# A change to a kernel

A Trainium2 kernel in Tile for eight cores. Each change is traced through the code before it is run; then its result is given, and at the end why.

## The inputs

From the reference program:

~~~python
kernel_name = 'mk_adj_preln_d4_adj_r2_6e7de7'
~~~

The reference program's inputs, by name, type and shape, before any split over the cores:

~~~text
x: bfloat16 [1354, 256]
adj: bfloat16 [1354, 1354]
L0_gnn_t: bfloat16 [1]
L0_gnn_weight: bfloat16 [256, 256]
L1_gnn_W1: bfloat16 [256, 64]
L1_gnn_W2: bfloat16 [64, 64]
L1_gnn_W3: bfloat16 [256, 64]
L1_gnn_U1: bfloat16 [2, 256, 256]
L1_gnn_U2: bfloat16 [2, 256, 256]
L1_gnn_U3: bfloat16 [2, 256, 256]
L1_gnn_gamma: bfloat16 [256]
L1_gnn_beta: bfloat16 [256]
L2_gnn_Wq: bfloat16 [256, 2048]
L2_gnn_Wk: bfloat16 [256, 2048]
L2_gnn_Wv: bfloat16 [256, 2048]
L2_gnn_Wout: bfloat16 [2048, 256]
L3_gnn_W_sa: bfloat16 [256, 256]
L3_gnn_a_sa: bfloat16 [1, 512]
L3_gnn_W_gcnb: bfloat16 [256, 256]
L3_gnn_b_gcnb: bfloat16 [256]
L3_gnn_Wa: bfloat16 [1, 512]
L3_gnn_ba: bfloat16 [1]
L3_gnn_Wb: bfloat16 [1, 512]
L3_gnn_bb: bfloat16 [1]
~~~

## The kernel

This version passes the check below.

~~~python
from concourse import bass, mybir
BF = mybir.dt.bfloat16
F32 = mybir.dt.float32
I16 = mybir.dt.int16
A = mybir.AluOpType
ACT = mybir.ActivationFunctionType
AX = mybir.AxisListType
GROUPS = [list(range(8))]
N, D, H, W, B = 1354, 256, 88, 176, 11
NS = 8 * W
PADQ, PADV = 72, 16
MID = 2.0 ** -6
STARTS = [168 * c + (c + 1) // 4 for c in range(8)]
def input_shard_spec():
    return {}
def kernel(tc, ins, outs):
    nc = tc.nc
    pid = nc.partition_id()
    row0 = pid * 168 + (pid + 1) // 4
    off = pid * 10 - ((pid + 1) // 4) * 8
    V, S, G, T = nc.vector, nc.scalar, nc.gpsimd, nc.tensor
    stack = []
    def enter(cm):
        stack.append(cm)
        return cm.__enter__()
    def leave():
        stack.pop().__exit__(None, None, None)
    sb = enter(tc.sbuf_pool(name="sb", bufs=1))
    wk = enter(tc.sbuf_pool(name="wk", bufs=2))
    dr = enter(tc.tile_pool(name="dr", bufs=1, space=bass.MemoryType.DRAM))
    p1 = enter(tc.tile_pool(name="p1", bufs=1, reuse_waits="tile"))
    ps = enter(tc.psum_pool(name="psA", bufs=1))
    mbufs = 4
    def bank(dt=F32, tag="m", bufs=None):
        bufs = bufs or mbufs
        return ps.tile([128, 512 if dt == F32 else 1024], dt, name=tag + ("b" if dt == BF else ""), tag=tag, bufs=bufs)
    adj = ins["adj"]
    xo = sb.tile([H, 2, D], BF, name="xo")
    nc.sync.dma_start(out=xo[:], in_=ins["x"][bass.ds(row0, W), :].rearrange("(h p) d -> p h d", h=2))
    adjc = p1.tile([H, 2, N], BF, name="adjc")
    nc.sync.dma_start(out=adjc[:], in_=adj[bass.ds(row0, W), :].rearrange("(h p) c -> p h c", h=2))
    w0 = p1.tile([128, 2, D], BF, name="w0")
    nc.sync.dma_start(out=w0[:], in_=ins["L0_gnn_weight"].rearrange("(k p) c -> p k c", p=128))
    tsb = p1.tile([128, 1], BF, name="tsb")
    nc.sync.dma_start(out=tsb[:], in_=ins["L0_gnn_t"][:].partition_broadcast(128))
    w1 = p1.tile([128, 2, 64], BF, name="w1")
    w3 = p1.tile([128, 2, 64], BF, name="w3")
    w2 = p1.tile([64, 64], BF, name="w2")
    nc.sync.dma_start(out=w1[:], in_=ins["L1_gnn_W1"].rearrange("(k p) c -> p k c", p=128))
    nc.sync.dma_start(out=w3[:], in_=ins["L1_gnn_W3"].rearrange("(k p) c -> p k c", p=128))
    nc.sync.dma_start(out=w2[:], in_=ins["L1_gnn_W2"][:, :])
    bulk = []
    def load(dst, src):
        bulk.append(nc.sync.dma_start(out=dst, in_=src))
    us = [p1.tile([128, 2, 2, D], BF, name="u" + nm) for nm in ("U1", "U2", "U3")]
    gam = p1.tile([H, D], BF, name="gam")
    bet = p1.tile([H, D], BF, name="bet")
    acol = p1.tile([128, 11, W], BF, name="acol")
    wq = sb.tile([128, 2, 2048], BF, name="wq")
    wkk = sb.tile([128, 2, 2048], BF, name="wkk")
    wv = sb.tile([128, 2, 2048], BF, name="wv")
    wout = sb.tile([128, 16, D], BF, name="wout")
    adjf = sb.tile([128, 11, N], BF, name="adjf")
    wsa = sb.tile([128, 2, D], BF, name="wsa")
    asa = sb.tile([128, 2, 2], BF, name="asa")
    wg = sb.tile([128, 2, D + 2], BF, name="wg")
    wab2 = sb.tile([128, 2, 2], BF, name="wab2")
    bab = sb.tile([H, 2], BF, name="bab")
    bgb = sb.tile([H, D], BF, name="bgb")
    def bulk_loads():
        load(acol[:, 0:10, :], adj[0:1280, bass.ds(row0, W)].rearrange("(t p) c -> p t c", p=128))
        load(acol[0:74, 10, :], adj[1280:1354, bass.ds(row0, W)])
        for u, nm in zip(us, ("U1", "U2", "U3")):
            load(u[:], ins["L1_gnn_" + nm].rearrange("s (k p) c -> p s k c", p=128))
        load(adjf[:, 0:5, :], adj[0:640, :].rearrange("(t p) c -> p t c", p=128))
        load(adjf[:, 5:10, :], adj[640:1280, :].rearrange("(t p) c -> p t c", p=128))
        load(adjf[0:74, 10, :], adj[1280:1354, :])
        load(gam[:], ins["L1_gnn_gamma"][:].partition_broadcast(H))
        load(bet[:], ins["L1_gnn_beta"][:].partition_broadcast(H))
        load(wkk[:], ins["L2_gnn_Wk"].rearrange("(k p) c -> p k c", p=128))
        load(wq[:], ins["L2_gnn_Wq"].rearrange("(k p) c -> p k c", p=128))
        load(wv[:], ins["L2_gnn_Wv"].rearrange("(k p) c -> p k c", p=128))
        load(wout[:], ins["L2_gnn_Wout"].rearrange("(k p) c -> p k c", p=128))
        load(wsa[:], ins["L3_gnn_W_sa"].rearrange("(k p) c -> p k c", p=128))
        for lr in range(2):
            for k in range(2):
                load(asa[:, k, lr:lr + 1], ins["L3_gnn_a_sa"][0:1, 256 * lr + 128 * k:256 * lr + 128 * k + 128].rearrange("o p -> p o"))
        load(wg[:, :, 0:D], ins["L3_gnn_W_gcnb"].rearrange("(k p) c -> p k c", p=128))
        for j, nm in enumerate(("L3_gnn_Wa", "L3_gnn_Wb")):
            for k in range(2):
                load(wg[:, k, D + j:D + j + 1], ins[nm][0:1, 128 * k:128 * k + 128].rearrange("o p -> p o"))
                load(wab2[:, k, j:j + 1], ins[nm][0:1, 256 + 128 * k:256 + 128 * k + 128].rearrange("o p -> p o"))
        load(bab[:, 0:1], ins["L3_gnn_ba"][:].partition_broadcast(H))
        load(bab[:, 1:2], ins["L3_gnn_bb"][:].partition_broadcast(H))
        load(bgb[:], ins["L3_gnn_b_gcnb"][:].partition_broadcast(H))
    half = sb.tile([128, 2], F32, name="half")
    V.memset(half[:], -0.5)
    idf = sb.tile([128, 128], F32, name="idf")
    V.memset(idf[:], 0.0)
    G.affine_select(out=idf[:], in_=idf[:], compare_op=A.not_equal, fill=1.0, base=0, pattern=[[-1, 128]], channel_multiplier=1)
    idb = sb.tile([128, 128], BF, name="idb")
    ones = sb.tile([128, 128], BF, name="ones")
    xall = [p1.tile([128, B, D + 2], BF, name=f"xall{s}") for s in range(2)]
    ktall = [p1.tile([67, NS], BF, name=f"ktall{s}") for s in range(2)]
    qt = [p1.tile([67, W], BF, name=f"qt{s}") for s in range(2)]
    hml = p1.tile([H, 2, 3], BF, name="hml")
    bits = p1.tile([H, 11, 128], BF, name="bits")
    def later_constants():
        V.memset(ones[:], 1.0)
        for s in range(2):
            V.memset(xall[s][:, :, D:D + 1], 1.0)
            V.memset(ktall[s][64:67, :], 1.0)
            V.memset(ktall[s][64:65, :], 0.0)
            for R in range(7):
                V.memset(ktall[s][64:65, 616 + H * R + STARTS[R + 1] - STARTS[R]:792 + H * R], -30000.0)
            V.memset(qt[s][64:67, :], 0.0)
            V.memset(qt[s][64:65, :], 1.0)
        V.memset(hml[:], 1.0)
        for m in range(11):
            V.memset(bits[:, m, :], float(2 ** m))
    def broadcasts(*trip):
        with tc.collective(replica_groups=GROUPS, shared_outs=[t[0] for t in trip], sems=len(trip)) as cc:
            for sem, (dst, src, pat) in zip(cc.sems, trip):
                n = cc.remote_dma_broadcast_einops(dst, src, remote_sem=sem, repeat=pat, **({"sizes": {"b": B}} if "(a b)" in pat else {"sizes": {"h": 2}} if "(h c)" in pat else {}))
                cc.wait_inc(sem, n, acquire=[dst])
    def rows(dst, src):
        return [(dst[64 * h:64 * h + 64], src[:, h, :], "R (a b) d -> S (R a) b d") for h in range(2)]
    def stats(src):
        bs = wk.tile([H, 2, 6], F32, name="bs")
        mv = wk.tile([H, 2, 2], F32, name="mv")
        ve = wk.tile([H, 2], F32, name="ve")
        rs = wk.tile([H, 2], F32, name="rs")
        for h in range(2):
            V.bn_stats(out=bs[:, h, :], in_=src[:, h, :])
        for h in range(2):
            V.bn_aggr(out=mv[:, h, :], in_=bs[:, h, :])
        V.tensor_scalar(ve[:], mv[:, :, 1], 1e-5, None, op0=A.add)
        G.tensor_tensor(rs[:], ve[:], half[0:H, :], op=A.pow)
        return mv, rs
    def ln_relu(src, dst, f32=None):
        mv, rs = stats(src)
        t = f32 if f32 is not None else wk.tile([H, 2, D], BF, name="lnt")
        for h in range(2):
            V.tensor_scalar(t[:, h, :], src[:, h, :], mv[:, h, 0:1], rs[:, h:h + 1], op0=A.subtract, op1=A.mult)
        if f32 is not None:
            V.tensor_scalar(f32[:], f32[:], 0.0, None, op0=A.max)
            V.tensor_copy(dst, f32[:])
        else:
            V.tensor_scalar(dst, t[:], 0.0, None, op0=A.max)
    def transpose_rows(src, dst, dt=BF, idn=None, evac=None, p=None):
        nk = dst.shape[1]
        p = p or bank(dt)
        pv = p[:, 0:nk * W].rearrange("p (k h r) -> p k h r", k=nk, h=2)
        for h in range(2):
            for k in range(nk):
                T.transpose(pv[:, k, h, :], src[:, h, 128 * k:128 * k + 128], (idn or idb)[0:H, 0:H])
        (evac or V.tensor_copy)(dst, p[:, 0:nk * W].rearrange("p (k r) -> p k r", k=nk))
    h0 = p1.tile([H, 2, D], BF, name="h0")
    ln_relu(xo, h0[:])
    h0all = p1.tile([128, B, D], BF, name="h0all")
    broadcasts(*rows(h0all, h0))
    V.tensor_copy(idb[:], idf[:])
    later_constants()
    adjw = p1.tile([H, 2, 2, 8, H], BF, name="adjw")
    V.memset(adjw[:, :, 1, 0:7, 80:H], 0.0)
    for k in range(2):
        n = 80 if k else H
        V.tensor_copy(adjw[:, :, k, 0:3, 0:n], adjc[:, :, 0:504].rearrange("p h (r i) -> p h r i", r=3)[:, :, :, H * k:H * k + n])
        V.tensor_copy(adjw[:, :, k, 3:7, 0:n], adjc[:, :, 505:1177].rearrange("p h (r i) -> p h r i", r=4)[:, :, :, H * k:H * k + n])
        V.tensor_copy(adjw[:, :, k, 7, :], adjc[:, :, 1178 + H * k:1266 + H * k])
    V.tensor_copy(adjw[:, :, 1, 2, 80:81], adjc[:, :, 504:505])
    V.tensor_copy(adjw[:, :, 1, 6, 80:81], adjc[:, :, 1177:1178])
    adjT = sb.tile([128, B, W], BF, name="adjT")
    for g in range(3):
        nb = min(4, B - 4 * g)
        p = bank(BF)
        for q in range(nb):
            for h in range(2):
                T.transpose(p[:, W * q + H * h:W * q + H * h + H], adjw[:, h, :, :, :].rearrange("p k r i -> p (k r i)")[:, 4 * g + q::B], idb[0:H, 0:H])
        (S.copy if g == 1 else V.tensor_copy)(adjT[:, 4 * g:4 * g + nb, :].rearrange("p b r -> p (b r)"), p[:, 0:W * nb])
    tsf = p1.tile([128, 2], F32, name="tsf")
    V.tensor_copy(tsf[:, 0:1], tsb[:])
    V.tensor_scalar(tsf[:, 1:2], tsf[:, 0:1], -1.0, 1.0, op0=A.mult, op1=A.add)
    h0T = p1.tile([128, 2, W], BF, name="h0T")
    transpose_rows(h0, h0T[:], evac=lambda o, i: V.tensor_scalar(o, i, tsf[:, 1:2], None, op0=A.mult))
    w1T = p1.tile([64, 2, 128], BF, name="w1T")
    p = bank(BF)
    for k in range(2):
        T.transpose(p[0:64, 128 * k:128 * k + 128], w1[:, k, :], idb[:])
    S.copy(w1T[:].rearrange("p a b -> p (a b)"), p[0:64, 0:256])
    w12 = p1.tile([128, 2, 64], BF, name="w12")
    p = bank()
    for k in range(2):
        T.matmul(p[:, 64 * k:64 * k + 64], lhsT=w1T[:, k, :], rhs=w2[:], start=True, stop=True)
    S.copy(w12[:].rearrange("p a b -> p (a b)"), p[:, 0:128])
    aggT = p1.tile([128, 2, W], BF, name="aggT")
    p = bank()
    for dch in range(2):
        for b in range(B):
            T.matmul(p[:, W * dch:W * dch + W], lhsT=h0all[:, b, 128 * dch:128 * dch + 128], rhs=adjT[:, b, :], start=b == 0, stop=b == B - 1)
    V.scalar_tensor_tensor(aggT[:], p[:, 0:2 * W].rearrange("p (k r) -> p k r", k=2), tsf[:, 0:1], h0T[:], op0=A.mult, op1=A.add)
    x1 = sb.tile([H, 2, D], F32, name="x1")
    p = bank()
    for h in range(2):
        for k in range(2):
            T.matmul(p[0:H, D * h:D * h + D], lhsT=aggT[:, k, H * h:H * h + H], rhs=w0[:, k, :], start=k == 0, stop=k == 1)
    V.tensor_tensor(x1[:].rearrange("p h d -> p (h d)"), p[0:H, :], xo[:].rearrange("p h d -> p (h d)"), op=A.add)
    own = [p1.tile([H, 2, D], BF, name=f"xa{s}") for s in range(3)]
    ln_relu(x1, own[0][:])
    xfb = [p1.tile([H, 2, 2 * D], BF, name=f"xfb{s}") for s in range(2)]
    xfball = p1.tile([128, B, 2 * D], BF, name="xfball")
    rfb = p1.tile([H, 2, 2], F32, name="rfb")
    zp = None
    ET = p1.tile([128, B, W], BF, name="ET")
    mk = [p1.tile([128, B, H], BF, name=f"mk{h}") for h in range(2)]
    thr = [p1.tile([128, H], BF, name=f"thr{h}") for h in range(2)]
    first = None
    def z_terms(lhs, u, s, n0, nn):
        for h in range(2):
            for k in range(2):
                T.matmul(zp[h][0:H, 0:D], lhsT=lhs[:, k, H * h:H * h + H], rhs=u[:, s, k, :], start=n0 + k == 0, stop=n0 + k == nn - 1)
    def bias_piece(k, after):
        t, c0 = k // 2, 677 * (k % 2)
        n = min(128, N - 128 * t)
        mb = p1.tile([128, 677], BF, name="mb_", bufs=4)
        i = V.tensor_scalar(mb[0:n, :], adjf[0:n, t, c0:c0 + 677], 0.0, -5e5, op0=A.is_equal, op1=A.mult)
        order(i, after)
        G.tensor_tensor(adjf[0:n, t, c0:c0 + 677], adjf[0:n, t, c0:c0 + 677], mb[0:n, :], op=A.add)
    def order(i, after, cls="NoSync"):
        tc.add_manual_dep(i.ins, after.ins.name, mybir.DependencyInfo(getattr(mybir.DependencyClass, cls), mybir.DependencyReason.DATA), reason="placement")
    for s in range(2):
        xT = p1.tile([128, 2, W], BF, name=f"xT{s}")
        transpose_rows(own[s], xT[:])
        p = bank()
        for k in range(2):
            T.matmul(p[0:64, 0:W], lhsT=w3[:, k, :], rhs=xT[:, k, :], start=k == 0, stop=k == 1)
        kown = p1.tile([64, W], BF, name=f"kown{s}")
        V.tensor_copy(kown[:], p[0:64, 0:W])
        broadcasts((ktall[s][0:64, :].rearrange("p (h r c) -> p h r c", h=2, r=8), kown[:], "R p (h c) -> S p h R c"), *rows(xall[s][:, :, 0:D], own[s]))
        p = bank()
        for k in range(2):
            T.matmul(p[0:64, 0:W], lhsT=w12[:, k, :], rhs=xT[:, k, :], start=k == 0, stop=k == 1)
        S.copy(qt[s][0:64, :], p[0:64, 0:W])
        nm3 = p1.tile([H, 2, 3], F32, name=f"nm3{s}")
        nmx = p1.tile([H, 2], F32, name=f"nmx{s}")
        p = None
        for h in range(2):
            for c in range(3):
                c1 = min(NS, 512 * c + 512)
                L = bank()
                T.matmul(L[0:H, 0:c1 - 512 * c], lhsT=qt[s][:, H * h:H * h + H], rhs=ktall[s][:, 512 * c:c1], start=True, stop=True)
                r = V.tensor_reduce(nm3[:, h, c:c + 1], L[0:H, 0:c1 - 512 * c], axis=AX.X, op=A.max)
                first = first or r
            V.tensor_reduce(nmx[:, h:h + 1], nm3[:, h, :], axis=AX.X, op=A.max, negate=True)
            V.tensor_copy(hml[:, h, 1:2], nmx[:, h:h + 1])
            V.tensor_tensor(hml[:, h, 2:3], nmx[:, h:h + 1], hml[:, h, 1:2], op=A.subtract)
            p = bank(tag="q0", bufs=1)
            T.matmul(p[64:67, 0:H], lhsT=hml[:, h, :], rhs=idb[0:H, 0:H], start=True, stop=True)
            V.tensor_copy(qt[s][64:67, H * h:H * h + H], p[64:67, 0:H])
        if s == 0:
            bulk_loads()
            for i in bulk:
                tc.add_manual_dep(i.ins, first.ins.name, mybir.DependencyInfo(mybir.DependencyClass.Sync, mybir.DependencyReason.DATA), reason="bulk loads after the first gathers")
        for g in range(6):
            nb = min(2, B - 2 * g)
            p = bank()
            for q in range(nb):
                T.matmul(p[:, W * q:W * q + W], lhsT=ktall[s][:, 2 * g + q::B], rhs=qt[s][:], start=True, stop=True)
            S.activation(ET[:, 2 * g:2 * g + nb, :].rearrange("p b r -> p (b r)"), p[:, 0:W * nb], ACT.Exp)
        goal = p1.tile([H, 2], F32, name=f"goal{s}")
        for h in range(2):
            p = bank(tag=f"q{h}", bufs=1)
            for b in range(B):
                T.matmul(p[0:H, 0:1], lhsT=ET[:, b, H * h:H * h + H], rhs=ones[:, 0:1], start=b == 0, stop=b == B - 1)
            V.tensor_scalar(goal[:, h:h + 1], p[0:H, 0:1], 0.9, None, op0=A.mult)
        for h in range(2):
            V.memset(thr[h][:], MID)
        for m in range(10, -1, -1):
            for h in range(2):
                e = ET[:, :, H * h:H * h + H]
                i = V.tensor_tensor(mk[h][:], e, thr[h][:].unsqueeze(1).to_broadcast([128, B, H]), op=A.is_gt)
                if h == 0:
                    bias_piece(11 * s + 10 - m, i)
                p = bank(tag=f"q{h}", bufs=1)
                for b in range(B):
                    T.matmul(p[0:H, 0:H], lhsT=ET[:, b, H * h:H * h + H], rhs=mk[h][:, b, :], start=b == 0, stop=b == B - 1)
                dg = wk.tile([H, H], BF, name="dg")
                V.scalar_tensor_tensor(dg[:], p[0:H, 0:H], goal[:, h:h + 1], idb[0:H, 0:H], op0=A.is_ge, op1=A.mult)
                T.matmul(p[:, 256:256 + H], lhsT=bits[:, m, :], rhs=dg[:], start=True, stop=True)
                ti = thr[h][:].bitcast(I16)
                V.scalar_tensor_tensor(ti, p[:, 256:256 + H], float(-(2 ** (m - 1)) if m else -1), ti, op0=A.add, op1=A.add)
        for h in range(2):
            e = ET[:, :, H * h:H * h + H]
            V.tensor_tensor(mk[h][:], e, thr[h][:].unsqueeze(1).to_broadcast([128, B, H]), op=A.is_gt)
            V.tensor_tensor(mk[h][:], mk[h][:], e, op=A.mult)
        if s == 0:
            p = bank(tag="z0", bufs=1)
            for h in range(2):
                for t in range(11):
                    kk = min(128, N - 128 * t)
                    T.matmul(p[0:H, h:h + 1], lhsT=acol[0:kk, t, H * h:H * h + H], rhs=ones[0:kk, 0:1], start=t == 0, stop=t == 10)
            V.tensor_copy(rfb[:, :, 1], p[0:H, 0:2])
            for h in range(2):
                p = bank(tag="z1", bufs=1)
                for b in range(B):
                    T.matmul(p[0:H, 0:D + 1], lhsT=adjT[:, b, H * h:H * h + H], rhs=xall[0][:, b, 0:D + 1], start=b == 0, stop=b == B - 1)
                V.tensor_copy(rfb[:, h, 0:1], p[0:H, D:D + 1])
                V.tensor_scalar(rfb[:, h, :], rfb[:, h, :], 1.0, 1e-12, op0=A.add, op1=A.max)
                V.reciprocal(rfb[:, h, :], rfb[:, h, :])
                y = wk.tile([H, D], F32, name="y")
                V.tensor_tensor(y[:], p[0:H, 0:D], own[0][:, h, :], op=A.add)
                for q in range(2):
                    S.activation(xfb[0][:, h, D * q:D * q + D], y[:], ACT.Copy, scale=rfb[:, h, q:q + 1])
            broadcasts(*rows(xfball, xfb[0]))
        else:
            for h in range(2):
                p = bank(tag=f"z{h}", bufs=1)
                for b in range(B):
                    T.matmul(p[0:H, :], lhsT=adjT[:, b, H * h:H * h + H], rhs=xfball[:, b, :], start=b == 0, stop=b == B - 1)
                y2 = wk.tile([H, 2 * D], F32, name="y2")
                V.tensor_tensor(y2[:], p[0:H, :], xfb[0][:, h, :], op=A.add)
                for q in range(2):
                    S.activation(xfb[1][:, h, D * q:D * q + D], y2[:, D * q:D * q + D], ACT.Copy, scale=rfb[:, h, q:q + 1])
            fT = [p1.tile([128, 4, W], BF, name=f"fT{i}") for i in range(2)]
            for i in range(2):
                transpose_rows(xfb[i], fT[i][:], evac=S.copy, p=bank(BF, tag="z0", bufs=1))
            zp = [bank(tag=f"z{h}", bufs=1) for h in range(2)]
            n = 0
            for i in range(2):
                for q in range(2):
                    z_terms(fT[i][:, 2 * q:2 * q + 2, :], us[q], i, n, 12)
                    n += 2
            z_terms(xT[:], us[2], 0, n, 12)
        for h in range(2):
            p = bank()
            for b in range(B):
                T.matmul(p[0:H, 0:D + 1], lhsT=mk[h][:, b, :], rhs=xall[s][:, b, 0:D + 1], start=b == 0, stop=b == B - 1)
            rc = wk.tile([H, 1], F32, name="rc")
            V.reciprocal(rc[:], p[0:H, D:D + 1])
            if h:
                S.activation(own[s + 1][:, h, :], p[0:H, 0:D], ACT.Copy, scale=rc[:])
            else:
                V.tensor_scalar(own[s + 1][:, h, :], p[0:H, 0:D], rc[:], None, op0=A.mult)
    aT = p1.tile([128, 2, W], BF, name="aT")
    transpose_rows(own[2], aT[:])
    z_terms(aT[:], us[2], 1, 10, 12)
    y1 = p1.tile([H, 2, D], F32, name="y1")
    for h in range(2):
        V.tensor_tensor(y1[:, h, :], zp[h][0:H, 0:D], own[0][:, h, :], op=A.add)
    mv, rs = stats(y1)
    x2 = sb.tile([H, 2, D], F32, name="x2")
    xb = p1.tile([H, 2, D], F32, name="xb")
    V.tensor_tensor(xb[:], x1[:], bet[:].unsqueeze(1).to_broadcast([H, 2, D]), op=A.add)
    for h in range(2):
        V.tensor_scalar(x2[:, h, :], y1[:, h, :], mv[:, h, 0:1], rs[:, h:h + 1], op0=A.subtract, op1=A.mult)
    V.tensor_tensor(x2[:], x2[:], gam[:].unsqueeze(1).to_broadcast([H, 2, D]), op=A.mult)
    V.tensor_tensor(x2[:], x2[:], xb[:], op=A.add)
    leave()
    leave()
    p2 = enter(tc.tile_pool(name="p2", bufs=1, reuse_waits="tile"))
    ps = enter(tc.psum_pool(name="psB", bufs=1))
    mbufs = 8
    h2 = p2.tile([H, 2, D], BF, name="h2")
    ln_relu(x2, h2[:])
    h2T = p2.tile([128, 2, W], BF, name="h2T")
    transpose_rows(h2, h2T[:])
    qT = p2.tile([128, 2, 1496], BF, name="qT")
    kT = p2.tile([128, 2, 1496], BF, name="kT")
    vloc = p2.tile([H, 2, 2048], BF, name="vloc")
    ev = 0
    for dst, w, sc in ((kT, wkk, 1.0), (qT, wq, 1.0 / 32)):
        for dch in range(2):
            for c0 in range(0, 8, 2):
                p = bank()
                for ci in range(2):
                    col = (c0 + ci) * 256 + 128 * dch
                    for k in range(2):
                        T.matmul(p[:, W * ci:W * ci + W], lhsT=w[:, k, col:col + 128], rhs=h2T[:, k, :], start=k == 0, stop=k == 1)
                o = dst[:, dch, bass.ds(PADQ - off, NS)].rearrange("p (r c) -> p c r", c=8)[:, c0:c0 + 2, :]
                i = p[:, 0:2 * W].rearrange("p (c r) -> p c r", c=2)
                ev += 1
                if ev % 2:
                    V.tensor_scalar(o, i, sc, None, op0=A.mult)
                else:
                    S.activation(o, i, ACT.Copy, scale=sc)
    for h in range(2):
        for c in range(4):
            p = bank()
            for k in range(2):
                T.matmul(p[0:H, :], lhsT=h2T[:, k, H * h:H * h + H], rhs=wv[:, k, 512 * c:512 * c + 512], start=k == 0, stop=k == 1)
            (V.tensor_copy if c % 2 else S.copy)(vloc[:, h, 512 * c:512 * c + 512], p[0:H, :])
    vd = dr.tile([PADV + NS + 64, D], BF, name="vd")
    nc.sync.dma_start(out=vd[PADV:PADV + NS, :].rearrange("(h p c) d -> p h (c d)", h=2, p=H), in_=vloc[:])
    vt = p2.tile([128, 11, D], BF, name="vt")
    nc.sync.dma_start(out=vt[:, 0:10, :], in_=vd[bass.ds(off + PADV, 1280), :].rearrange("(t p) d -> p t d", p=128))
    nc.sync.dma_start(out=vt[0:74, 10, :], in_=vd[bass.ds(off + PADV + 1280, 74), :])
    leave()
    ps = enter(tc.psum_pool(name="psC", bufs=1))
    a2a = p2.tile([128, 8, 2, W], BF, name="a2a")
    rmx = p2.tile([128, 11], F32, name="rmx")
    rsm = p2.tile([128, 11], F32, name="rsm")
    def av(t, n, AT):
        o = ps.tile([128, 2, 128], F32, name="O", tag="O", bufs=2)
        for dch in range(2):
            for k in range(11):
                kk = min(128, N - 128 * k)
                T.matmul(o[:, dch, 0:n], lhsT=vt[0:kk, k, 128 * dch:128 * dch + 128], rhs=AT[0:kk, k, 0:n], start=k == 0, stop=k == 10)
        for c in range(8):
            lo, hi = max(STARTS[c], 128 * t), min(STARTS[c] + W, 128 * t + n)
            if lo < hi:
                (V.tensor_copy if c % 2 else S.copy)(a2a[:, c, :, lo - STARTS[c]:hi - STARTS[c]], o[:, :, lo - 128 * t:hi - 128 * t])
    pend = None
    for t in range(11):
        n = min(128, N - 128 * t)
        L = ps.tile([128, 1536], F32, name="LB", tag="L")
        for c0 in range(0, N, 512):
            c1 = min(N, c0 + 512)
            for k in range(2):
                T.matmul(L[0:n, c0:c1], lhsT=qT[:, k, PADQ + 128 * t:PADQ + 128 * t + n], rhs=kT[:, k, PADQ + c0:PADQ + c1], start=k == 0, stop=k == 1)
        lb = p2.tile([128, N], F32, name="lb", bufs=2)
        V.tensor_tensor_reduce(lb[0:n, :], L[0:n, 0:N], adjf[0:n, t, :], 2.0, -3e38, op0=A.add, op1=A.max, accum_out=rmx[0:n, t:t + 1])
        nm = wk.tile([128, 1], F32, name="nm")
        V.tensor_scalar(nm[0:n, :], rmx[0:n, t:t + 1], -1.0, None, op0=A.mult)
        e = p2.tile([128, N], BF, name="e", bufs=2)
        S.activation(e[0:n, :], lb[0:n, :], ACT.Exp, bias=nm[0:n, :], scale=1.0, accum_out=rsm[0:n, t:t + 1])
        sc = wk.tile([128, 1], F32, name="sc")
        V.reciprocal(sc[0:n, :], rsm[0:n, t:t + 1])
        V.scalar_tensor_tensor(sc[0:n, :], rmx[0:n, t:t + 1], -5e5, sc[0:n, :], op0=A.is_gt, op1=A.mult)
        en = p2.tile([128, N], BF, name="en", bufs=2)
        V.tensor_scalar(en[0:n, :], e[0:n, :], sc[0:n, :], None, op0=A.mult)
        AT = p2.tile([128, 11, 128], BF, name="AT", bufs=2)
        for g in range(2):
            nb = 7 if g == 0 else 4
            p = ps.tile([128, 1024], BF, name="tp", tag="T", bufs=3)
            for q in range(nb):
                k = 7 * g + q
                kk = min(128, N - 128 * k)
                T.transpose(p[0:kk, 128 * q:128 * q + n], en[0:n, 128 * k:128 * k + kk], idb[0:n, 0:n])
            pv = p[:].rearrange("p (t r) -> p t r", t=8)
            if g == 0:
                S.copy(AT[:, 0:7, 0:n], pv[:, 0:7, 0:n])
            else:
                V.tensor_copy(AT[:, 7:10, 0:n], pv[:, 0:3, 0:n])
                V.tensor_copy(AT[0:74, 10, 0:n], pv[0:74, 3, 0:n])
        if pend:
            av(*pend)
        pend = (t, n, AT)
    av(*pend)
    leave()
    hall = p2.tile([128, 8, 2, W], BF, name="hall")
    with tc.collective(replica_groups=GROUPS, shared_outs=[hall[:]], sems=1) as cc:
        (recv,) = cc.sems
        n = cc.remote_dma_broadcast_einops(hall[:].rearrange("p s k r -> p s (k r)"), a2a[:].rearrange("p s k r -> p s (k r)"), remote_sem=recv, rearrange="R p S f -> S p R f")
        cc.wait_inc(recv, n, acquire=[hall[:]])
    ps = enter(tc.psum_pool(name="psD", bufs=1))
    wsaT = sb.tile([128, 2, D], BF, name="wsaT")
    p = bank(BF)
    for ko in range(2):
        for kd in range(2):
            T.transpose(p[:, 256 * ko + 128 * kd:256 * ko + 128 * kd + 128], wsa[:, kd, 128 * ko:128 * ko + 128], idb[:])
    S.copy(wsaT[:].rearrange("p a b -> p (a b)"), p[:, 0:512])
    vecs = sb.tile([128, 2, 4], F32, name="vecs")
    p = bank()
    for kd in range(2):
        for ko in range(2):
            T.matmul(p[:, 2 * kd:2 * kd + 2], lhsT=wsaT[:, ko, 128 * kd:128 * kd + 128], rhs=asa[:, ko, :], start=ko == 0, stop=ko == 1)
    V.tensor_copy(vecs[:, :, 0:2], p[:, 0:4].rearrange("p (a b) -> p a b", a=2))
    V.tensor_copy(vecs[:, :, 2:4], wab2[:])
    slrep = sb.tile([128, 2, 128], F32, name="slrep")
    onesf = sb.tile([128, 128], F32, name="onesf")
    V.memset(onesf[:], 1.0)
    for k in range(2):
        V.tensor_scalar(slrep[:, k, :], onesf[:], vecs[:, k, 0:1], None, op0=A.mult)
    m01 = sb.tile([128, B, W], BF, name="m01")
    V.tensor_scalar(m01[:], adjT[:], 0.0, None, op0=A.not_equal)
    x3 = sb.tile([H, 2, D], F32, name="x3")
    for h in range(2):
        p = bank()
        for k in range(16):
            T.matmul(p[0:H, 0:D], lhsT=hall[:, k // 2, k % 2, H * h:H * h + H], rhs=wout[:, k, :], start=k == 0, stop=k == 15)
        V.tensor_tensor(x3[:, h, :], p[0:H, 0:D], x2[:, h, :], op=A.add)
    leave()
    leave()
    p3 = enter(tc.tile_pool(name="p3", bufs=1, reuse_waits="tile"))
    ps = enter(tc.psum_pool(name="psE", bufs=1))
    ea = p3.tile([128, B, 2, W], BF, name="ea")
    V.tensor_copy(ea[:, :, 1, :], adjT[:])
    h3f = p3.tile([H, 2, D], F32, name="h3f")
    g3w = p3.tile([H, 2, D // 2 + 1], F32, name="g3w")
    g3 = g3w[:].bitcast(BF)
    ln_relu(x3, g3[:, :, 0:D], f32=h3f)
    h3T = p3.tile([128, 2, W], F32, name="h3T")
    transpose_rows(h3f, h3T[:], dt=F32, idn=idf)
    own4 = sb.tile([H, 2, 4], F32, name="own4")
    p = bank()
    for h in range(2):
        for k in range(2):
            T.matmul(p[0:H, 4 * h:4 * h + 4], lhsT=h3T[:, k, H * h:H * h + H], rhs=vecs[:, k, :], start=k == 0, stop=k == 1)
    V.tensor_copy(g3w[:, :, D // 2:], p[0:H, 0:8].rearrange("p (a b) -> p a b", a=2)[:, :, 1:2])
    V.tensor_copy(own4[:], p[0:H, 0:8].rearrange("p (a b) -> p a b", a=2))
    g3wall = p3.tile([128, B, D // 2 + 1], F32, name="g3wall")
    g3all = g3wall[:].bitcast(BF)
    broadcasts(*rows(g3wall, g3w))
    slB = p3.tile([128, W], F32, name="slB")
    p = bank()
    for k in range(2):
        T.matmul(p[:, 0:W], lhsT=slrep[:, k, :], rhs=h3T[:, k, :], start=k == 0, stop=k == 1)
    V.tensor_copy(slB[:], p[:, 0:W])
    for b0, b1 in ((0, 3), (3, 7), (7, 11)):
        nb = b1 - b0
        sc_ = p3.tile([128, 4, W], F32, name="scr", bufs=2)
        V.tensor_tensor(sc_[:, 0:nb, :], slB[:].unsqueeze(1).to_broadcast([128, nb, W]), g3wall[:, b0:b1, D // 2].unsqueeze(2).to_broadcast([128, nb, W]), op=A.add)
        V.scalar_tensor_tensor(sc_[:, 0:nb, :], sc_[:, 0:nb, :], 0.01, sc_[:, 0:nb, :], op0=A.mult, op1=A.max)
        eb = p3.tile([128, 4, W], BF, name="eb", bufs=2)
        S.activation(eb[:, 0:nb, :], sc_[:, 0:nb, :], ACT.Exp, scale=-1.0)
        V.tensor_tensor(ea[:, b0:b1, 0, :], eb[:, 0:nb, :], m01[:, b0:b1, :], op=A.mult)
    pe = [bank() for _ in range(2)]
    ehT = p3.tile([128, 2, 2, W], BF, name="ehT")
    pes = bank()
    for b in range(B):
        for dch in range(2):
            T.matmul(pe[dch][:, 0:2 * W], lhsT=g3all[:, b, 128 * dch:128 * dch + 128], rhs=ea[:, b, :, :].rearrange("p a r -> p (a r)"), start=b == 0, stop=b == B - 1)
    for h in range(2):
        for b in range(B):
            T.matmul(pes[0:H, h:h + 1], lhsT=ea[:, b, 0, H * h:H * h + H], rhs=ones[:, 0:1], start=b == 0, stop=b == B - 1)
    V.tensor_copy(ehT[:, 0, :, :].rearrange("p a r -> p (a r)"), pe[0][:, 0:2 * W])
    S.copy(ehT[:, 1, :, :].rearrange("p a r -> p (a r)"), pe[1][:, 0:2 * W])
    esr = sb.tile([H, 2], F32, name="esr")
    V.tensor_scalar(esr[:], pes[0:H, 0:2], 1e-5, None, op0=A.add)
    V.reciprocal(esr[:], esr[:])
    bsum = sb.tile([H, 2, 2], F32, name="bsum")
    V.tensor_tensor(bsum[:], own4[:, :, 2:4], bab[:].unsqueeze(1).to_broadcast([H, 2, 2]), op=A.add)
    ob = p3.tile([H, 2, D], BF, name="ob")
    for h in range(2):
        pa = bank()
        pb = bank()
        for k in range(2):
            T.matmul(pb[0:H, 0:D + 2], lhsT=ehT[:, k, 1, H * h:H * h + H], rhs=wg[:, k, :], start=k == 0, stop=k == 1)
        for k in range(2):
            T.matmul(pa[0:H, 0:D], lhsT=ehT[:, k, 0, H * h:H * h + H], rhs=wsa[:, k, :], start=k == 0, stop=k == 1)
        at = wk.tile([H, 2], F32, name="at")
        V.tensor_tensor(at[:], pb[0:H, D:D + 2], bsum[:, h, :], op=A.add)
        S.activation(at[:], at[:], ACT.Tanh, scale=0.5)
        V.tensor_scalar(at[:], at[:], 0.5, 0.5, op0=A.mult, op1=A.add)
        V.tensor_tensor(at[:, 0:1], at[:, 0:1], esr[:, h:h + 1], op=A.mult)
        zb = wk.tile([H, D], F32, name="zb")
        V.tensor_tensor(zb[:], pb[0:H, 0:D], bgb[:], op=A.add)
        V.tensor_scalar(zb[:], zb[:], at[:, 1:2], None, op0=A.mult)
        V.scalar_tensor_tensor(zb[:], pa[0:H, 0:D], at[:, 0:1], zb[:], op0=A.mult, op1=A.add)
        S.activation(zb[:], zb[:], ACT.Tanh, scale=0.5)
        V.tensor_scalar(zb[:], zb[:], 0.5, 0.5, op0=A.mult, op1=A.add)
        V.tensor_tensor(ob[:, h, :], zb[:], x3[:, h, :], op=A.add)
    oall = p3.tile([H, 8, 2, D], BF, name="oall")
    broadcasts((oall[:], ob[:], "R p h d -> S p R h d"))
    leave()
    out = outs[0]
    for c in range(8):
        s0 = STARTS[c]
        m = (STARTS[c + 1] if c < 7 else N) - s0 - H
        nc.sync.dma_start(out=out[s0:s0 + H, :], in_=oall[:, c, 0, :])
        nc.scalar.dma_start(out=out[s0 + H:s0 + H + m, :], in_=oall[0:m, c, 1, :])
    while stack:
        leave()
~~~

## The check

Each version is built for the chip and then run in the instruction-level simulator with its race detector on. The run must end, and the outputs must be finite and agree with the reference within bounds. A version can fail by a data race, a semaphore race, a deadlock, NaN or inf, wrong values, a read of memory that it has not written, or a refusal by the build. The simulator fills memory that was never written with NaN and refuses most reads of bytes that still belong to an earlier tile. Tile gives a tile its slot at its first write; tiles of one tag take their slots in the order in which the code first writes them, while other ready work may be reordered; a deadlock over slots is found when the kernel is built.

## Change 1, to the kernel above

~~~diff
--- before.py
+++ after.py
@@ -10,6 +10,7 @@
 NS = 8 * W
 PADQ, PADV = 72, 16
 MID = 2.0 ** -6
+PARTS = [(0, 60), (60, 60), (120, 56)]
 STARTS = [168 * c + (c + 1) // 4 for c in range(8)]
 def input_shard_spec():
     return {}
@@ -30,7 +31,7 @@
     dr = enter(tc.tile_pool(name="dr", bufs=1, space=bass.MemoryType.DRAM))
     p1 = enter(tc.tile_pool(name="p1", bufs=1, reuse_waits="tile"))
     ps = enter(tc.psum_pool(name="psA", bufs=1))
-    mbufs = 4
+    mbufs = 3
     def bank(dt=F32, tag="m", bufs=None):
         bufs = bufs or mbufs
         return ps.tile([128, 512 if dt == F32 else 1024], dt, name=tag + ("b" if dt == BF else ""), tag=tag, bufs=bufs)
@@ -106,18 +107,27 @@
     hml = p1.tile([H, 2, 3], BF, name="hml")
     bits = p1.tile([H, 11, 128], BF, name="bits")
     def later_constants():
-        V.memset(ones[:], 1.0)
+        def mset(ap, v):
+            order(V.memset(ap, v), ln0)
+        order(V.tensor_copy(idb[:], idf[:]), ln0)
         for s in range(2):
-            V.memset(xall[s][:, :, D:D + 1], 1.0)
-            V.memset(ktall[s][64:67, :], 1.0)
-            V.memset(ktall[s][64:65, :], 0.0)
-            for R in range(7):
-                V.memset(ktall[s][64:65, 616 + H * R + STARTS[R + 1] - STARTS[R]:792 + H * R], -30000.0)
-            V.memset(qt[s][64:67, :], 0.0)
-            V.memset(qt[s][64:65, :], 1.0)
-        V.memset(hml[:], 1.0)
+            mset(xall[s][:, :, D:D + 1], 1.0)
+            mset(qt[s][64:67, :], 0.0)
+            mset(qt[s][64:65, :], 1.0)
+        mset(ones[:], 1.0)
+        mset(hml[:], 1.0)
         for m in range(11):
-            V.memset(bits[:, m, :], float(2 ** m))
+            mset(bits[:, m, :], float(2 ** m))
+    for s in range(2):
+        G.memset(ktall[s][64:67, :], 1.0)
+        G.memset(ktall[s][64:65, :], 0.0)
+        for h, R0, n in ((1, 0, 2), (1, 3, 3)):
+            c0 = 704 + H * R0 + 80
+            G.memset(ktall[s][64:65, 704:NS].rearrange("p (r c) -> p r c", r=8)[:, R0:R0 + n, 80:H], -30000.0)
+        for R in (2, 6):
+            G.memset(ktall[s][64:65, 704 + H * R + 81:704 + H * R + H], -30000.0)
+    def order(i, after, cls="NoSync"):
+        tc.add_manual_dep(i.ins, after.ins.name, mybir.DependencyInfo(getattr(mybir.DependencyClass, cls), mybir.DependencyReason.DATA), reason="placement")
     def broadcasts(*trip):
         with tc.collective(replica_groups=GROUPS, shared_outs=[t[0] for t in trip], sems=len(trip)) as cc:
             for sem, (dst, src, pat) in zip(cc.sems, trip):
@@ -139,27 +149,30 @@
         return mv, rs
     def ln_relu(src, dst, f32=None):
         mv, rs = stats(src)
-        t = f32 if f32 is not None else wk.tile([H, 2, D], BF, name="lnt")
+        c = wk.tile([H, 2, D], F32, name="lnt")
         for h in range(2):
-            V.tensor_scalar(t[:, h, :], src[:, h, :], mv[:, h, 0:1], rs[:, h:h + 1], op0=A.subtract, op1=A.mult)
+            V.tensor_scalar(c[:, h, :], src[:, h, :], mv[:, h, 0:1], 0.0, op0=A.subtract, op1=A.max)
+        t = f32[:] if f32 is not None else dst
+        i = V.tensor_scalar(t[:, 0, :], c[:, 0, :], rs[:, 0:1], None, op0=A.mult)
+        S.activation(t[:, 1, :], c[:, 1, :], ACT.Copy, scale=rs[:, 1:2])
         if f32 is not None:
-            V.tensor_scalar(f32[:], f32[:], 0.0, None, op0=A.max)
-            V.tensor_copy(dst, f32[:])
-        else:
-            V.tensor_scalar(dst, t[:], 0.0, None, op0=A.max)
-    def transpose_rows(src, dst, dt=BF, idn=None, evac=None, p=None):
+            i = V.tensor_copy(dst[:, 0, :], t[:, 0, :])
+            S.copy(dst[:, 1, :], t[:, 1, :])
+        return i
+    def transpose_rows(src, dst, dt=BF, idn=None, evac=None, p=None, after=None):
         nk = dst.shape[1]
         p = p or bank(dt)
         pv = p[:, 0:nk * W].rearrange("p (k h r) -> p k h r", k=nk, h=2)
         for h in range(2):
             for k in range(nk):
-                T.transpose(pv[:, k, h, :], src[:, h, 128 * k:128 * k + 128], (idn or idb)[0:H, 0:H])
+                i = T.transpose(pv[:, k, h, :], src[:, h, 128 * k:128 * k + 128], (idn or idb)[0:H, 0:H])
+                if after is not None:
+                    order(i, after)
         (evac or V.tensor_copy)(dst, p[:, 0:nk * W].rearrange("p (k r) -> p k r", k=nk))
     h0 = p1.tile([H, 2, D], BF, name="h0")
-    ln_relu(xo, h0[:])
+    ln0 = ln_relu(xo, h0[:])
     h0all = p1.tile([128, B, D], BF, name="h0all")
     broadcasts(*rows(h0all, h0))
-    V.tensor_copy(idb[:], idf[:])
     later_constants()
     adjw = p1.tile([H, 2, 2, 8, H], BF, name="adjw")
     V.memset(adjw[:, :, 1, 0:7, 80:H], 0.0)
@@ -212,22 +225,23 @@
     rfb = p1.tile([H, 2, 2], F32, name="rfb")
     zp = None
     ET = p1.tile([128, B, W], BF, name="ET")
-    mk = [p1.tile([128, B, H], BF, name=f"mk{h}") for h in range(2)]
-    thr = [p1.tile([128, H], BF, name=f"thr{h}") for h in range(2)]
+    Em = p1.tile([128, B, W], BF, name="Em")
+    mk = [p1.tile([128, B, n], BF, name=f"mk{g}") for g, (_, n) in enumerate(PARTS)]
+    thr = [p1.tile([128, n], BF, name=f"thr{g}") for g, (_, n) in enumerate(PARTS)]
     first = None
     def z_terms(lhs, u, s, n0, nn):
         for h in range(2):
             for k in range(2):
-                T.matmul(zp[h][0:H, 0:D], lhsT=lhs[:, k, H * h:H * h + H], rhs=u[:, s, k, :], start=n0 + k == 0, stop=n0 + k == nn - 1)
+                i = T.matmul(zp[h][0:H, 0:D], lhsT=lhs[:, k, H * h:H * h + H], rhs=u[:, s, k, :], start=n0 + k == 0, stop=n0 + k == nn - 1)
+                if n0 + k == 0:
+                    order(i, lt)
     def bias_piece(k, after):
         t, c0 = k // 2, 677 * (k % 2)
         n = min(128, N - 128 * t)
         mb = p1.tile([128, 677], BF, name="mb_", bufs=4)
-        i = V.tensor_scalar(mb[0:n, :], adjf[0:n, t, c0:c0 + 677], 0.0, -5e5, op0=A.is_equal, op1=A.mult)
-        order(i, after)
-        G.tensor_tensor(adjf[0:n, t, c0:c0 + 677], adjf[0:n, t, c0:c0 + 677], mb[0:n, :], op=A.add)
-    def order(i, after, cls="NoSync"):
-        tc.add_manual_dep(i.ins, after.ins.name, mybir.DependencyInfo(getattr(mybir.DependencyClass, cls), mybir.DependencyReason.DATA), reason="placement")
+        order(S.activation(mb[0:n, :], adjf[0:n, t, c0:c0 + 677], ACT.Sign), after, "Sync")
+        S.activation(mb[0:n, :], mb[0:n, :], ACT.Square, scale=512.0)
+        G.scalar_tensor_tensor(adjf[0:n, t, c0:c0 + 677], mb[0:n, :], -262144.0, adjf[0:n, t, c0:c0 + 677], op0=A.add, op1=A.add)
     for s in range(2):
         xT = p1.tile([128, 2, W], BF, name=f"xT{s}")
         transpose_rows(own[s], xT[:])
@@ -265,34 +279,62 @@
             nb = min(2, B - 2 * g)
             p = bank()
             for q in range(nb):
-                T.matmul(p[:, W * q:W * q + W], lhsT=ktall[s][:, 2 * g + q::B], rhs=qt[s][:], start=True, stop=True)
+                lt = T.matmul(p[:, W * q:W * q + W], lhsT=ktall[s][:, 2 * g + q::B], rhs=qt[s][:], start=True, stop=True)
             S.activation(ET[:, 2 * g:2 * g + nb, :].rearrange("p b r -> p (b r)"), p[:, 0:W * nb], ACT.Exp)
-        goal = p1.tile([H, 2], F32, name=f"goal{s}")
-        for h in range(2):
-            p = bank(tag=f"q{h}", bufs=1)
+        goal = p1.tile([64, 3], F32, name=f"goal{s}")
+        for g, (g0, gw) in enumerate(PARTS):
+            p = bank(tag=f"q{g}", bufs=1)
             for b in range(B):
-                T.matmul(p[0:H, 0:1], lhsT=ET[:, b, H * h:H * h + H], rhs=ones[:, 0:1], start=b == 0, stop=b == B - 1)
-            V.tensor_scalar(goal[:, h:h + 1], p[0:H, 0:1], 0.9, None, op0=A.mult)
-        for h in range(2):
-            V.memset(thr[h][:], MID)
-        for m in range(10, -1, -1):
-            for h in range(2):
-                e = ET[:, :, H * h:H * h + H]
-                i = V.tensor_tensor(mk[h][:], e, thr[h][:].unsqueeze(1).to_broadcast([128, B, H]), op=A.is_gt)
-                if h == 0:
+                T.matmul(p[0:gw, 0:1], lhsT=ET[:, b, g0:g0 + gw], rhs=ones[:, 0:1], start=b == 0, stop=b == B - 1)
+            V.tensor_scalar(goal[0:gw, g:g + 1], p[0:gw, 0:1], 0.9, None, op0=A.mult)
+        def final(g):
+            g0, gw = PARTS[g]
+            e = ET[:, :, g0:g0 + gw]
+            V.tensor_tensor(mk[g][:], e, thr[g][:].unsqueeze(1).to_broadcast([128, B, gw]), op=A.is_gt)
+            V.tensor_tensor(Em[:, :, g0:g0 + gw], mk[g][:], e, op=A.mult)
+        last = [None]
+        def seq(i):
+            if last[0] is not None:
+                order(i, last[0])
+            last[0] = i
+            return i
+        def mask(g):
+            g0, gw = PARTS[g]
+            return seq(V.tensor_tensor(mk[g][:], ET[:, :, g0:g0 + gw], thr[g][:].unsqueeze(1).to_broadcast([128, B, gw]), op=A.is_gt))
+        def decide(g, m):
+            gw = PARTS[g][1]
+            p = bank(tag=f"q{g}", bufs=1)
+            g0 = PARTS[g][0]
+            for b in range(B):
+                T.matmul(p[0:gw, 0:gw], lhsT=ET[:, b, g0:g0 + gw], rhs=mk[g][:, b, :], start=b == 0, stop=b == B - 1)
+            dg = wk.tile([64, 64], BF, name="dg", bufs=3)
+            i = seq(V.scalar_tensor_tensor(dg[0:gw, 0:gw], p[0:gw, 0:gw], goal[0:gw, g:g + 1], idb[0:gw, 0:gw], op0=A.is_ge, op1=A.mult))
+            T.matmul(p[:, 256:256 + gw], lhsT=bits[0:gw, m, :], rhs=dg[0:gw, 0:gw], start=True, stop=True)
+            return i, p
+        def update(g, m, p):
+            gw = PARTS[g][1]
+            ti = thr[g][:].bitcast(I16)
+            seq(V.scalar_tensor_tensor(ti, p[:, 256:256 + gw], float(-(2 ** (m - 1)) if m else -1), ti, op0=A.add, op1=A.add))
+        for g in range(3):
+            V.memset(thr[g][:], MID)
+        rounds = list(range(10, -1, -1))
+        for g in range(3):
+            mask(g)
+        prev = None
+        for m in rounds:
+            for g in range(3):
+                i, p = decide(g, m)
+                if g == 0:
                     bias_piece(11 * s + 10 - m, i)
-                p = bank(tag=f"q{h}", bufs=1)
-                for b in range(B):
-                    T.matmul(p[0:H, 0:H], lhsT=ET[:, b, H * h:H * h + H], rhs=mk[h][:, b, :], start=b == 0, stop=b == B - 1)
-                dg = wk.tile([H, H], BF, name="dg")
-                V.scalar_tensor_tensor(dg[:], p[0:H, 0:H], goal[:, h:h + 1], idb[0:H, 0:H], op0=A.is_ge, op1=A.mult)
-                T.matmul(p[:, 256:256 + H], lhsT=bits[:, m, :], rhs=dg[:], start=True, stop=True)
-                ti = thr[h][:].bitcast(I16)
-                V.scalar_tensor_tensor(ti, p[:, 256:256 + H], float(-(2 ** (m - 1)) if m else -1), ti, op0=A.add, op1=A.add)
-        for h in range(2):
-            e = ET[:, :, H * h:H * h + H]
-            V.tensor_tensor(mk[h][:], e, thr[h][:].unsqueeze(1).to_broadcast([128, B, H]), op=A.is_gt)
-            V.tensor_tensor(mk[h][:], mk[h][:], e, op=A.mult)
+                if prev:
+                    update(*prev)
+                    if prev[1]:
+                        mask(prev[0])
+                    else:
+                        final(prev[0])
+                prev = (g, m, p)
+        update(*prev)
+        final(prev[0])
         if s == 0:
             p = bank(tag="z0", bufs=1)
             for h in range(2):
@@ -316,14 +358,15 @@
             for h in range(2):
                 p = bank(tag=f"z{h}", bufs=1)
                 for b in range(B):
-                    T.matmul(p[0:H, :], lhsT=adjT[:, b, H * h:H * h + H], rhs=xfball[:, b, :], start=b == 0, stop=b == B - 1)
+                    i = T.matmul(p[0:H, :], lhsT=adjT[:, b, H * h:H * h + H], rhs=xfball[:, b, :], start=b == 0, stop=b == B - 1)
+                    order(i, lt)
                 y2 = wk.tile([H, 2 * D], F32, name="y2")
                 V.tensor_tensor(y2[:], p[0:H, :], xfb[0][:, h, :], op=A.add)
                 for q in range(2):
                     S.activation(xfb[1][:, h, D * q:D * q + D], y2[:, D * q:D * q + D], ACT.Copy, scale=rfb[:, h, q:q + 1])
             fT = [p1.tile([128, 4, W], BF, name=f"fT{i}") for i in range(2)]
             for i in range(2):
-                transpose_rows(xfb[i], fT[i][:], evac=S.copy, p=bank(BF, tag="z0", bufs=1))
+                transpose_rows(xfb[i], fT[i][:], evac=S.copy, p=bank(BF, tag="z0", bufs=1), after=lt)
             zp = [bank(tag=f"z{h}", bufs=1) for h in range(2)]
             n = 0
             for i in range(2):
@@ -334,7 +377,7 @@
         for h in range(2):
             p = bank()
             for b in range(B):
-                T.matmul(p[0:H, 0:D + 1], lhsT=mk[h][:, b, :], rhs=xall[s][:, b, 0:D + 1], start=b == 0, stop=b == B - 1)
+                T.matmul(p[0:H, 0:D + 1], lhsT=Em[:, b, H * h:H * h + H], rhs=xall[s][:, b, 0:D + 1], start=b == 0, stop=b == B - 1)
             rc = wk.tile([H, 1], F32, name="rc")
             V.reciprocal(rc[:], p[0:H, D:D + 1])
             if h:
@@ -425,7 +468,7 @@
         S.activation(e[0:n, :], lb[0:n, :], ACT.Exp, bias=nm[0:n, :], scale=1.0, accum_out=rsm[0:n, t:t + 1])
         sc = wk.tile([128, 1], F32, name="sc")
         V.reciprocal(sc[0:n, :], rsm[0:n, t:t + 1])
-        V.scalar_tensor_tensor(sc[0:n, :], rmx[0:n, t:t + 1], -5e5, sc[0:n, :], op0=A.is_gt, op1=A.mult)
+        V.scalar_tensor_tensor(sc[0:n, :], rmx[0:n, t:t + 1], -2e5, sc[0:n, :], op0=A.is_gt, op1=A.mult)
         en = p2.tile([128, N], BF, name="en", bufs=2)
         V.tensor_scalar(en[0:n, :], e[0:n, :], sc[0:n, :], None, op0=A.mult)
         AT = p2.tile([128, 11, 128], BF, name="AT", bufs=2)
~~~

### Trace

1. Hunks in order.
 - `PARTS` gives column groups (0,60), (60,60), (120,56).
 - `mbufs` goes from 4 to 3.
 - `later_constants` orders its Vector writes behind `ln0`, and `idb` moves into it.
 - Rows 64:67 of `ktall` are now written by GpSimd.
 - `order` moves up.
 - `ln_relu` uses an fp32 scratch and splits the scaling between Vector and Scalar.
 - `transpose_rows` gets `after`.
 - `Em` is new; `mk` and `thr` become three tiles each.
 - `z_terms` is ordered behind `lt`.
 - `bias_piece` moves to Scalar plus a GpSimd `scalar_tensor_tensor`.
 - The threshold search is software-pipelined over three groups, with tags `q0`, `q1`, `q2` and a `seq` chain.
 - The attention matmul reads `Em`.
 - The empty-row cut becomes -2e5.

2. PSUM in `psA`. Tag `m` takes 3 banks, `q0`, `q1`, `q2` one each, `z0`, `z1` one each: 3+3+2 = 8, exactly the eight banks. Before it was 4+2+2 = 8. Does any place need four `m` tiles at once? Each is evacuated before the code goes on: `L` is reduced at once, the logits are exponentiated at once. `pe`, `pes`, `pa` and `pb` live in `psE`, after `mbufs = 8`. No excess.

3. Names. `order` is defined before `later_constants()` is called, and `ln0` is assigned before that call. `lt` is read in `z_terms` only when `n0 + k == 0`, which occurs in the s=1 pass after the logits; the final call has n0=10. The closures resolve.

4. `ktall` mask. STARTS is 0, 168, 336, 505, 673, 841, 1009, 1178, with differences 168, 168, 169, 168, 168, 168, 169. The old range was 616+88R+diff to 792+88R: 784+88R for R=0,1,3,4,5 and 785+88R for R=2,6. The new one: 704+88·R+80 = 784+88R over R in {0,1} and {3,4,5}, and +81 for {2,6}. Equal. The three writes to row 64 are all on GpSimd, and partitions 64 to 66 belong to one Q7 core; Tile tracks the overlaps as well. The broadcast writes rows 0:64 only.

5. Constants. The `ones`, `hml`, `bits`, `qt` rows and the column D of `xall` are all still written, now behind `ln0`. `ln0` is the Vector `tensor_scalar` of half 0, so each edge is Vector to Vector. `idb` reads `idf` after the GpSimd select by a tracked dependency. Does any input of `ln0` need `idb` or `ones`? `stats` uses `half` and `xo` only. No cycle.

6. `ln_relu`. Old: relu((x−mean)·rs). New: max(x−mean, 0)·rs. rs is (var+1e-5)^-0.5 > 0, so the relu commutes. A pointer scalar with a 0.0 immediate is legal. Half 1 goes by `ACT.Copy` with `scale=rs[:, 1:2]`, an fp32 [88,1] operand, as `rfb` is used elsewhere. In the fp32 case both halves of `h3f` are written, then both halves of `g3[:, :, 0:D]`. The broadcast waits for both writers through tile tracking.

7. Space. Additions: `Em` 11·176·2 = 3872 bytes, `lnt` 2·1024 = 2048 more, `dg` small; `mk` stays 3872 in all. A rough sum: `sb` about 84 KB, `wk` about 13 KB, `p1` about 99 KB, near 196,000 bytes against about 208 KiB = 212,992. Over 15 KB remain.

8. Search schedule, first trips. Masks 0, 1, 2 are made. m=10: decide(0), bias piece 0, no update; decide(1), update(0), mask(0); decide(2), update(1), mask(1). m=9: decide(0) takes a new `q0` tile; the old one had its last read in update(0,10), earlier in the code. Then update(2,10), mask(2); decide(1,9) takes `q1`, released by update(1,10). With one slot per tag, could `seq` force a cycle? The Vector chain is dg0, dg1, upd0, mask0, dg2, upd1, mask1, dg0', upd2, mask2, dg1'. dg0' needs mask0 and upd0, both before it; dg1' needs mask1, before it. All edges point forward.

9. Last trips. At m=0: decide(0,0), then update(2,1) with `prev[1]` = 1, so mask(2); decide(1,0), update(0,0), final(0); decide(2,0), update(1,0), final(1). After the loop come update(2,0) and final(2). Each group gets 11 updates and one final mask. The s=1 `memset` of `thr` follows the final reads by tracking.

10. Shapes in `decide`. The first matmul gives [60,60] or [56,56]; `goal[0:gw]`, `idb[0:gw,0:gw]` and `dg[0:gw,0:gw]` all have those rows written. The second has K=gw and output [128,gw] at columns 256 on. Its start flag clears the bank's bits but no data, and it depends on `dg`, whose Vector read of the diagonal is thus complete. Every tensor operand starts at partition 0. `dg` has three buffers and is dead after its matmul.

11. `Em`. Groups cover 0–59, 60–119, 120–175: 176 columns with no gap. The readers take 0–87 and 88–175; the second group spans both, so each reader waits on two groups. The value is mask·E as before. Every byte read has been written.

12. Bias. Sign gives 0 for zero and ±1 otherwise; Square with scale 512 gives 0 or 262144, a power of two and exact in bf16. GpSimd adds -262144 and then adj: adj for a link, -262144 for none. All operands are in SBUF, so no PSUM rule is met. The Trainium skill does not say whether this fused instruction is offered on GpSimd; that is a residual build risk. Pieces 0–21 cover t 0..10 with halves 0 and 677; the last has n=74, inside the loaded rows.

13. Empty-row cut. The score reduce carries a factor of 2.0, so an empty row reaches about -524288 plus logits, below -2e5, and gets 0; before it was about -999424 against -5e5. Linked rows stay far above. Exp of such a gap is 0 either way. The change is consistent.

14. New edges. The Sync edge goes from a Vector `dg` to a Scalar activation; that `dg` depends on nothing the piece produces. The four `mb_` slots free after the GpSimd add. `adjf` comes from loads that wait for `first`. The `lt` edges are TensorE to TensorE, and `lt` precedes the `z0` tiles in the code. No loop.

15. Forecast. No line yields a fault. The riskiest new access is the single-slot `q{g}` tile held across a pipelined update, closed by `update(*prev)` standing before the same group's next `decide`. The fused GpSimd instruction's legality is second. The version is expected to pass.

Verdict before the run: it passes the check (chance of passing: 83 in 100).

### Result

The version was refused by the build.

~~~text
ValueError: I-514: Engine Pool is invalid for TensorScalarPtr instruction. Must be DVE. A scalar_tensor_tensor runs only on the Vector engine (DVE), and the compiler refuses the program. Use nc.vector.scalar_tensor_tensor
~~~

## Trying a fix

Step 12 named this build risk: I-514 refuses `G.scalar_tensor_tensor` in `bias_piece`, a TensorScalarPtr form that Pool lacks. The -262144.0 must be added before the link value, or bf16 loses it; two `G.tensor_tensor` adds with a constant tile do this and keep the work off Vector.

~~~diff
--- before.py
+++ after.py
@@ -97,4 +97,6 @@
     half = sb.tile([128, 2], F32, name="half")
     V.memset(half[:], -0.5)
+    shift = p1.tile([128, 677], BF, name="shift")
+    G.memset(shift[:], -262144.0)
     idf = sb.tile([128, 128], F32, name="idf")
     V.memset(idf[:], 0.0)
@@ -242,5 +244,6 @@
         order(S.activation(mb[0:n, :], adjf[0:n, t, c0:c0 + 677], ACT.Sign), after, "Sync")
         S.activation(mb[0:n, :], mb[0:n, :], ACT.Square, scale=512.0)
-        G.scalar_tensor_tensor(adjf[0:n, t, c0:c0 + 677], mb[0:n, :], -262144.0, adjf[0:n, t, c0:c0 + 677], op0=A.add, op1=A.add)
+        G.tensor_tensor(mb[0:n, :], mb[0:n, :], shift[0:n, :], op=A.add)
+        G.tensor_tensor(adjf[0:n, t, c0:c0 + 677], adjf[0:n, t, c0:c0 + 677], mb[0:n, :], op=A.add)
     for s in range(2):
         xT = p1.tile([128, 2, W], BF, name=f"xT{s}")
~~~

`G.tensor_tensor` with add on bf16 tiles built before the change, so the refusal should go. The first sum is exactly 0 or -262144, both exact in bf16, and the second matches the fused result. `shift` costs 1354 bytes per partition against over 15 KB left. The build stopped early, so a fault in the pipelined search or in the `ktall` memsets may still show. Chance of passing: 80 in 100.

The patched version passed the check.

The pass confirms that this line caused the refusal and that the build accepts both `G.tensor_tensor` adds; it was not run on a chip. The patch cures the fault. It gives up the fused GpSimd instruction: each of the 22 pieces takes a second GpSimd add, and `shift` takes 1354 bytes per partition. Moving the bias off Vector is kept. No other printed line issues `scalar_tensor_tensor` through `G`.

## Why change 1 failed

An instruction must be one that the engine named in the call can issue, whatever its operands and memories. By the build's own message, `scalar_tensor_tensor` belongs to Vector alone. Before the change these lines kept to that: Vector formed the bias with `tensor_scalar`, GpSimd added it with a plain `tensor_tensor`, and each fused operation stood under `V`.

On a chip. The build refuses this version, so no program exists and nothing reaches a chip.

The trace in hindsight. Step 12 reached the deciding line and did not settle it. It checked the arithmetic and that all operands are in SBUF, and left "a residual build risk". Step 15 then said "No line yields a fault", which is false, and ranked that risk second, behind a `q{g}` slot question that step 8 had already closed by order.

The printed code gave a warning: every earlier fused use, such as `V.scalar_tensor_tensor(aggT[:], ...)` and the one that updates `ti`, stands on Vector, while the removed GpSimd line was a plain `tensor_tensor`. That pattern does not prove the rule, but it marks this line as a new pairing of engine and instruction. The diff's `G.memset` calls are also without precedent in the kernel, but the Trainium skill's GPSIMD Engine Reference lists `memset` among that engine's common operations. The fused line deserved first rank and a lower chance than 83.

Step 4 spoke of three writes to row 64 of `ktall`; the code issues six `G.memset` calls that touch it for each of the two values of `s`, and the refusal does not turn on that.

To carry over. When a change moves work to another engine or fuses two operations there, check that this engine accepts that exact instruction: `scalar_tensor_tensor` is Vector only, by the build's message, even with every operand in SBUF.
